# Feature sums moved from selector matmuls to a Vector reduction over the gathered rows, with a separate first-layer block for sums and dense inputs and even blocks of eight groups

A Trainium2 kernel in raw Bass, reviewed for correctness before it was run.

## The reference

~~~python
import numpy as np
import jax
import jax.numpy as jnp
def _softmax(x, axis=-1):
    return jax.nn.softmax(x, axis=axis)
def _gelu(x):
    return jax.nn.gelu(x, approximate=True)
def _silu(x):
    return jax.nn.silu(x)
def _sigmoid(x):
    return jax.nn.sigmoid(x)
def _layernorm(x, axis=-1, eps=1e-05):
    m = jnp.mean(x, axis=axis, keepdims=True)
    v = jnp.var(x, axis=axis, keepdims=True)
    return (x - m) / jnp.sqrt(v + eps)
def _scatter_add(tgt, idx, src, axis=0):
    return tgt.at[idx].add(src)
def _segment_sum(src, seg, n):
    return jax.ops.segment_sum(src, seg, n)
kernel_name = 'mk_dlrm_tower_d1_rec_r8_782db6'
def setup_inputs(seed: int=0):
    np.random.seed(seed)
    _w = jnp.asarray
    def _rec_inputs():
        import jax
        import jax.numpy as jnp
        _tk = jax.random.key(seed)
        dense_ctx = jax.random.normal(jax.random.fold_in(_tk, 190), (2048, 16), jnp.float32)
        ids = jnp.stack([jax.random.randint(jax.random.fold_in(_tk, 200 + f), (2048,), 0, v, jnp.int32) for f, v in enumerate([125000, 1000, 1000, 1250, 12500, 1000, 1250, 12500, 1250, 1000, 12500, 1250, 125000, 125000, 12500, 12500, 1000, 12500, 1000, 1250, 1000, 12500, 12500, 1250, 1000, 1250, 1000, 1000, 1000, 1250, 1000, 1250])], axis=1)
        tbl_0 = 0.05 * jax.random.normal(jax.random.fold_in(_tk, 500 + 0), (125000, 64), jnp.float32)
        tbl_1 = 0.05 * jax.random.normal(jax.random.fold_in(_tk, 500 + 1), (1000, 64), jnp.float32)
        tbl_2 = 0.05 * jax.random.normal(jax.random.fold_in(_tk, 500 + 2), (1000, 64), jnp.float32)
        tbl_3 = 0.05 * jax.random.normal(jax.random.fold_in(_tk, 500 + 3), (1250, 64), jnp.float32)
        tbl_4 = 0.05 * jax.random.normal(jax.random.fold_in(_tk, 500 + 4), (12500, 64), jnp.float32)
        tbl_5 = 0.05 * jax.random.normal(jax.random.fold_in(_tk, 500 + 5), (1000, 64), jnp.float32)
        tbl_6 = 0.05 * jax.random.normal(jax.random.fold_in(_tk, 500 + 6), (1250, 64), jnp.float32)
        tbl_7 = 0.05 * jax.random.normal(jax.random.fold_in(_tk, 500 + 7), (12500, 64), jnp.float32)
        tbl_8 = 0.05 * jax.random.normal(jax.random.fold_in(_tk, 500 + 8), (1250, 64), jnp.float32)
        tbl_9 = 0.05 * jax.random.normal(jax.random.fold_in(_tk, 500 + 9), (1000, 64), jnp.float32)
        tbl_10 = 0.05 * jax.random.normal(jax.random.fold_in(_tk, 500 + 10), (12500, 64), jnp.float32)
        tbl_11 = 0.05 * jax.random.normal(jax.random.fold_in(_tk, 500 + 11), (1250, 64), jnp.float32)
        tbl_12 = 0.05 * jax.random.normal(jax.random.fold_in(_tk, 500 + 12), (125000, 64), jnp.float32)
        tbl_13 = 0.05 * jax.random.normal(jax.random.fold_in(_tk, 500 + 13), (125000, 64), jnp.float32)
        tbl_14 = 0.05 * jax.random.normal(jax.random.fold_in(_tk, 500 + 14), (12500, 64), jnp.float32)
        tbl_15 = 0.05 * jax.random.normal(jax.random.fold_in(_tk, 500 + 15), (12500, 64), jnp.float32)
        tbl_16 = 0.05 * jax.random.normal(jax.random.fold_in(_tk, 500 + 16), (1000, 64), jnp.float32)
        tbl_17 = 0.05 * jax.random.normal(jax.random.fold_in(_tk, 500 + 17), (12500, 64), jnp.float32)
        tbl_18 = 0.05 * jax.random.normal(jax.random.fold_in(_tk, 500 + 18), (1000, 64), jnp.float32)
        tbl_19 = 0.05 * jax.random.normal(jax.random.fold_in(_tk, 500 + 19), (1250, 64), jnp.float32)
        tbl_20 = 0.05 * jax.random.normal(jax.random.fold_in(_tk, 500 + 20), (1000, 64), jnp.float32)
        tbl_21 = 0.05 * jax.random.normal(jax.random.fold_in(_tk, 500 + 21), (12500, 64), jnp.float32)
        tbl_22 = 0.05 * jax.random.normal(jax.random.fold_in(_tk, 500 + 22), (12500, 64), jnp.float32)
        tbl_23 = 0.05 * jax.random.normal(jax.random.fold_in(_tk, 500 + 23), (1250, 64), jnp.float32)
        tbl_24 = 0.05 * jax.random.normal(jax.random.fold_in(_tk, 500 + 24), (1000, 64), jnp.float32)
        tbl_25 = 0.05 * jax.random.normal(jax.random.fold_in(_tk, 500 + 25), (1250, 64), jnp.float32)
        tbl_26 = 0.05 * jax.random.normal(jax.random.fold_in(_tk, 500 + 26), (1000, 64), jnp.float32)
        tbl_27 = 0.05 * jax.random.normal(jax.random.fold_in(_tk, 500 + 27), (1000, 64), jnp.float32)
        tbl_28 = 0.05 * jax.random.normal(jax.random.fold_in(_tk, 500 + 28), (1000, 64), jnp.float32)
        tbl_29 = 0.05 * jax.random.normal(jax.random.fold_in(_tk, 500 + 29), (1250, 64), jnp.float32)
        tbl_30 = 0.05 * jax.random.normal(jax.random.fold_in(_tk, 500 + 30), (1000, 64), jnp.float32)
        tbl_31 = 0.05 * jax.random.normal(jax.random.fold_in(_tk, 500 + 31), (1250, 64), jnp.float32)
        _rk = jax.random.fold_in(_tk, 7)
        W_top1 = 0.0428746 * jax.random.normal(jax.random.fold_in(_tk, 801), (544, 512), jnp.float32)
        W_top2 = 0.0441942 * jax.random.normal(jax.random.fold_in(_tk, 802), (512, 256), jnp.float32)
        W_top3 = 0.0625 * jax.random.normal(jax.random.fold_in(_tk, 803), (256, 1), jnp.float32)
        b_top1 = jnp.zeros((512,), jnp.float32)
        b_top2 = jnp.zeros((256,), jnp.float32)
        return (dense_ctx, ids, tbl_0, tbl_1, tbl_2, tbl_3, tbl_4, tbl_5, tbl_6, tbl_7, tbl_8, tbl_9, tbl_10, tbl_11, tbl_12, tbl_13, tbl_14, tbl_15, tbl_16, tbl_17, tbl_18, tbl_19, tbl_20, tbl_21, tbl_22, tbl_23, tbl_24, tbl_25, tbl_26, tbl_27, tbl_28, tbl_29, tbl_30, tbl_31, W_top1, b_top1, W_top2, b_top2, W_top3)
    dense_ctx, ids, tbl_0, tbl_1, tbl_2, tbl_3, tbl_4, tbl_5, tbl_6, tbl_7, tbl_8, tbl_9, tbl_10, tbl_11, tbl_12, tbl_13, tbl_14, tbl_15, tbl_16, tbl_17, tbl_18, tbl_19, tbl_20, tbl_21, tbl_22, tbl_23, tbl_24, tbl_25, tbl_26, tbl_27, tbl_28, tbl_29, tbl_30, tbl_31, W_top1, b_top1, W_top2, b_top2, W_top3 = _rec_inputs()
    def _L0_rec_setup():
        import jax, jax.numpy as jnp
        import numpy as np
        B, F, D = (512, 32, 64)
        II, JJ = np.triu_indices(F, k=1)
        P = II.shape[0]
        key = jax.random.key(seed)
        kx, kk = jax.random.split(key)
        x = jax.random.normal(kx, (B, F, D), dtype=jnp.float32)
        kernels = jax.random.normal(kk, (P, D, D), dtype=jnp.float32) * 0.001
        return {'x': x, 'kernels': kernels}
    _L0_rec_all = _L0_rec_setup()
    _L0_rec_in = {k: v for k, v in _L0_rec_all.items() if k in ('kernels',)}
    del _L0_rec_all
    return {'dense_ctx': dense_ctx, 'ids': ids, 'tbl_0': tbl_0, 'tbl_1': tbl_1, 'tbl_2': tbl_2, 'tbl_3': tbl_3, 'tbl_4': tbl_4, 'tbl_5': tbl_5, 'tbl_6': tbl_6, 'tbl_7': tbl_7, 'tbl_8': tbl_8, 'tbl_9': tbl_9, 'tbl_10': tbl_10, 'tbl_11': tbl_11, 'tbl_12': tbl_12, 'tbl_13': tbl_13, 'tbl_14': tbl_14, 'tbl_15': tbl_15, 'tbl_16': tbl_16, 'tbl_17': tbl_17, 'tbl_18': tbl_18, 'tbl_19': tbl_19, 'tbl_20': tbl_20, 'tbl_21': tbl_21, 'tbl_22': tbl_22, 'tbl_23': tbl_23, 'tbl_24': tbl_24, 'tbl_25': tbl_25, 'tbl_26': tbl_26, 'tbl_27': tbl_27, 'tbl_28': tbl_28, 'tbl_29': tbl_29, 'tbl_30': tbl_30, 'tbl_31': tbl_31, 'W_top1': W_top1, 'b_top1': b_top1, 'W_top2': W_top2, 'b_top2': b_top2, 'W_top3': W_top3, 'L0_rec_kernels': _L0_rec_in['kernels']}
def reference(dense_ctx, ids, tbl_0, tbl_1, tbl_2, tbl_3, tbl_4, tbl_5, tbl_6, tbl_7, tbl_8, tbl_9, tbl_10, tbl_11, tbl_12, tbl_13, tbl_14, tbl_15, tbl_16, tbl_17, tbl_18, tbl_19, tbl_20, tbl_21, tbl_22, tbl_23, tbl_24, tbl_25, tbl_26, tbl_27, tbl_28, tbl_29, tbl_30, tbl_31, W_top1, b_top1, W_top2, b_top2, W_top3, L0_rec_kernels):
    import jax
    import jax.numpy as jnp
    def _L0_rec_ref(x, kernels):
        import jax, jax.numpy as jnp
        import numpy as np
        B, F, D = (512, 32, 64)
        II, JJ = np.triu_indices(F, k=1)
        P = II.shape[0]
        z = jnp.sum(x, axis=-1)
        xi = x[:, II, :]
        xj = x[:, JJ, :]
        outer = jnp.einsum('bpd,pde,bpe->bp', xi, kernels, xj)
        return jnp.concatenate([z, outer], axis=1)
    e = jnp.stack([tbl_0[ids[:, 0]], tbl_1[ids[:, 1]], tbl_2[ids[:, 2]], tbl_3[ids[:, 3]], tbl_4[ids[:, 4]], tbl_5[ids[:, 5]], tbl_6[ids[:, 6]], tbl_7[ids[:, 7]], tbl_8[ids[:, 8]], tbl_9[ids[:, 9]], tbl_10[ids[:, 10]], tbl_11[ids[:, 11]], tbl_12[ids[:, 12]], tbl_13[ids[:, 13]], tbl_14[ids[:, 14]], tbl_15[ids[:, 15]], tbl_16[ids[:, 16]], tbl_17[ids[:, 17]], tbl_18[ids[:, 18]], tbl_19[ids[:, 19]], tbl_20[ids[:, 20]], tbl_21[ids[:, 21]], tbl_22[ids[:, 22]], tbl_23[ids[:, 23]], tbl_24[ids[:, 24]], tbl_25[ids[:, 25]], tbl_26[ids[:, 26]], tbl_27[ids[:, 27]], tbl_28[ids[:, 28]], tbl_29[ids[:, 29]], tbl_30[ids[:, 30]], tbl_31[ids[:, 31]]], axis=1)
    z = _L0_rec_ref(e, L0_rec_kernels)
    z = z.reshape(z.shape[0], -1)
    h = jnp.concatenate([z, dense_ctx], axis=1)
    h = jnp.maximum(h @ W_top1 + b_top1, 0.0)
    h = jnp.maximum(h @ W_top2 + b_top2, 0.0)
    y = h @ W_top3
    return y
_drawn_inputs = setup_inputs
def setup_inputs(seed=0):
    import zlib
    import numpy as np
    out = dict(_drawn_inputs(seed))
    spreads = {'b_top1': (0.0, 0.1), 'b_top2': (0.0, 0.1)}
    factors = {'L0_rec_kernels': 64.0}
    for name, (base, spread) in spreads.items():
        noise = np.random.default_rng([zlib.crc32(name.encode()), seed]).standard_normal(out[name].shape)
        drawn = base * np.exp(spread * noise) if base else spread * noise
        out[name] = jnp.asarray(drawn.astype(out[name].dtype))
    for name, factor in factors.items():
        out[name] = (out[name] * factor).astype(out[name].dtype)
    return out
~~~

## The kernel before

This version passed the check below.

~~~python
from contextlib import ExitStack
import concourse.bass as bass
from concourse import mybir
B, F, D = 2048, 32, 64
DENSE, H1, H2 = 16, 512, 256
P = 128
NQ = 4
QB = B // NQ
TILES = QB // P
STAGES = F // 2
GATHERS = 2 * TILES
GR = 4
PR = 7
MR = 3
def pair_index(i, j):
    return i * F - i * (i + 1) // 2 + j - i - 1
DOUBLES = []
FIRST = []
for _a in range(STAGES):
    FIRST.append(len(DOUBLES))
    DOUBLES += [(_a, _a, _m, _m) for _m in range(_a)]
    if _a % 2:
        DOUBLES.append((_a - 1, _a, _a - 1, _a))
ND = len(DOUBLES)
GROUP = 4
NG = ND // GROUP
QUADS = ND // 2
BATCH = [[("u", 2 * g), ("u", 2 * g + 1)] for g in range(NG)]
for _s, _g in enumerate((19, 22, 27, 29)):
    BATCH[_g].append(("s", _s))
BLOCK_ENDS = [1, 9, 17, 24, 31]
BLOCK_OF = [sum(g > e for e in BLOCK_ENDS) for g in range(NG)]
NB = len(BLOCK_ENDS)
ROW = {}
for _b in range(NB):
    _all = [x for g in range(NG) if BLOCK_OF[g] == _b for x in BATCH[g]]
    assert len(_all) <= 16
    for _n, _x in enumerate(_all):
        ROW[_x] = (_b, _n, len(_all))
DENSE_ROW = 16
SUMS_UPTO = [sum(1 for h in range(g + 1) for k, _ in BATCH[h] if k == "s") for g in range(NG)]
K_LOADS = [4, 4, 8] + [16] * 7
K_OF = [n for n, size in enumerate(K_LOADS) for _ in range(size)]
BEFORE, AFTER = {}, {}
def group_of_stage(q, a):
    return 14 + 32 * (q - 1) + 2 * a
for _a in range(STAGES):
    _g = 0 if _a < 3 else min(FIRST[_a] // GROUP - (_a > 5), (4 * _a - 7) // 3)
    BEFORE.setdefault((0, _g), []).append(("x", 0, _a))
for _q in range(1, NQ):
    for _n in range(H1 // P):
        AFTER.setdefault((_q, 1 + 2 * _n), []).append(("h1", _q - 1, _n))
    for _n in range(H2 // P):
        AFTER.setdefault((_q, 9 + 2 * _n), []).append(("h2", _q - 1, _n))
    AFTER.setdefault((_q, 13), []).append(("y", _q - 1, 0))
    for _a in range(STAGES):
        AFTER.setdefault(divmod(group_of_stage(_q, _a), NG), []).append(("x", _q, _a))
ORDER = [e for q in range(NQ) for g in range(NG) for e in BEFORE.get((q, g), []) + AFTER.get((q, g), [])]
PLACE = {e: n for n, e in enumerate(ORDER)}
def z_slot(q, b):
    return NB if b == 0 and q % 2 else b
def dlrm_tower(nc, ids, tables, kmat, dense_t, w1, b1, w2, b2, w3, out):
    fp32, i32 = mybir.dt.float32, mybir.dt.int32
    ALU = mybir.AluOpType
    ACT = mybir.ActivationFunctionType
    ctx = ExitStack()
    with ctx:
        def sb(name, shape, dt=fp32):
            return ctx.enter_context(nc.sbuf_tensor(name, shape, dt))
        def pb(name, shape, dt=fp32):
            return ctx.enter_context(nc.psum_tensor(name, shape, dt))
        def sem(name):
            return ctx.enter_context(nc.semaphore(name))
        k_sb = sb("k_sb", [P, ND, P])
        x_t = sb("x_t", [P, 2, STAGES, QB])
        gathered = sb("gathered", [P, GR, TILES, 2, D])
        prod = sb("prod", [P, PR, 2, QB])
        z_sb = sb("z_sb", [P, NB + 1, QB])
        w1_sb = sb("w1_sb", [P, NB, H1])
        w2_sb = sb("w2_sb", [P, H1 // P, H2])
        h1_sb = sb("h1_sb", [P, H1 // P, QB])
        h2_sb = sb("h2_sb", [P, H2 // P, QB])
        y_sb = sb("y_sb", [1, QB])
        idx = sb("idx", [P, NQ * F * TILES], i32)
        ident = sb("ident", [P, P])
        sel = sb("sel", [P, 62])
        b1_sb = sb("b1_sb", [P, H1 // P])
        b2_sb = sb("b2_sb", [P, H2 // P])
        w3_sb = sb("w3_sb", [P, H2 // P])
        m_ps = pb("m_ps", [P, MR, 2, QB])
        acc = pb("acc", [P, QB])
        tr = pb("tr", [P, QB])
        zeroed = sem("zeroed")
        consts_ready = sem("consts_ready")
        sel_zeroed = sem("sel_zeroed")
        idx_loaded = sem("idx_loaded")
        k_loaded = [sem(f"k_loaded{n}") for n in range(len(K_LOADS))]
        small_loaded = sem("small_loaded")
        weights_loaded = sem("weights_loaded")
        dense_loaded = sem("dense_loaded")
        stage_gathered = [sem(f"stage_gathered{r}") for r in range(GR)]
        tr_filled = sem("tr_filled")
        tr_kept = sem("tr_kept")
        unit_done = sem("unit_done")
        prod_ready = sem("prod_ready")
        reduced = sem("reduced")
        summed = sem("summed")
        z_kept = sem("z_kept")
        h1_summed = sem("h1_summed")
        h1_ready = sem("h1_ready")
        h2_summed = sem("h2_summed")
        h2_ready = sem("h2_ready")
        y_summed = sem("y_summed")
        y_ready = sem("y_ready")
        y_stored = sem("y_stored")
        LAST = NQ - 1
        def place(what, q, n):
            return PLACE[what, q, n] + 1
        block = ctx.enter_context(nc.Block())
        @block.gpsimd
        def _(pool):
            nc.gpsimd.memset(ident[:], 0.0).then_inc(zeroed, 1)
            pool.wait_ge(zeroed, 1)
            nc.gpsimd.affine_select(out=ident[:], in_=ident[:], compare_op=ALU.not_equal, fill=1.0,
                                    base=0, pattern=[[-1, P]], channel_multiplier=1).then_inc(consts_ready, 1)
            pool.wait_ge(idx_loaded, 16)
            for G in range(NQ * STAGES):
                q, a = divmod(G, STAGES)
                if G >= GR:
                    pool.wait_ge(tr_filled, place("x", *divmod(G - GR, STAGES)))
                for n in range(GATHERS):
                    t, f = divmod(n, 2)
                    if q:
                        pool.wait_ge(prod_ready, GROUP * (group_of_stage(q, a) - 3) + n)
                    col = ((q * STAGES + a) * 2 + f) * TILES + t
                    nc.gpsimd.indirect_dma_start(
                        out=gathered[:, G % GR, t, f, :], out_offset=None, in_=tables[2 * (STAGES - 1 - a) + f],
                        in_offset=bass.IndirectOffsetOnAxis(ap=idx[:, col:col + 1], axis=0),
                    ).then_inc(stage_gathered[G % GR], 16)
        @block.sync
        def _(sp):
            sp.dma_start(idx[:], ids).then_inc(idx_loaded, 16)
            at = 0
            for n, size in enumerate(K_LOADS):
                sp.dma_start(k_sb[:, at:at + size, :], kmat[:, at * P:(at + size) * P].rearrange("p (d n) -> p d n", n=P)).then_inc(k_loaded[n], 16)
                at += size
            sp.dma_start(b1_sb[:], b1).then_inc(small_loaded, 16)
            sp.dma_start(b2_sb[:], b2).then_inc(small_loaded, 16)
            sp.dma_start(w3_sb[:], w3).then_inc(small_loaded, 16)
            sp.dma_start(w1_sb[:], w1.rearrange("(k p) n -> p k n", p=P)).then_inc(weights_loaded, 16)
            sp.dma_start(w2_sb[:], w2.rearrange("(k p) n -> p k n", p=P)).then_inc(weights_loaded, 16)
            for q in range(NQ):
                sp.wait_ge(z_kept, q * NB + 1)
                sp.dma_start(z_sb[DENSE_ROW:DENSE_ROW + DENSE, z_slot(q, 0), :],
                             dense_t[:, q * QB:(q + 1) * QB]).then_inc(dense_loaded, 16)
                if q:
                    sp.wait_ge(tr_kept, place("y", q - 1, 0))
                    sp.dma_start(out[:, (q - 1) * QB:q * QB], y_sb[:]).then_inc(y_stored, 16)
            sp.wait_ge(y_ready, 1)
            sp.dma_start(out[:, LAST * QB:NQ * QB], y_sb[:]).then_inc(y_stored, 16)
            sp.wait_ge(y_stored, 16 * NQ)
        @block.scalar
        def _(act):
            def keep_x(q, a):
                act.wait_ge(tr_filled, place("x", q, a))
                if q >= 2 and a == 0:
                    act.wait_ge(prod_ready, (q - 1) * ND)
                    act.wait_ge(reduced, (q - 1) * QUADS)
                    act.wait_ge(summed, (q - 1) * 4)
                nc.scalar.activation(x_t[:, q % 2, a, :], tr[:], ACT.Copy).then_inc(tr_kept, 1)
            def keep_h1(q, n):
                act.wait_ge(tr_filled, place("h1", q, n))
                nc.scalar.activation(h1_sb[:, n, :], tr[:], ACT.Relu, bias=b1_sb[:, n:n + 1]).then_inc(tr_kept, 1)
            def keep_h2(q, n):
                act.wait_ge(tr_filled, place("h2", q, n))
                nc.scalar.activation(h2_sb[:, n, :], tr[:], ACT.Relu, bias=b2_sb[:, n:n + 1]).then_inc(tr_kept, 1)
            def keep_y(q):
                act.wait_ge(tr_filled, place("y", q, 0))
                if q:
                    act.wait_ge(y_stored, 16 * q)
                nc.scalar.activation(y_sb[:], tr[0:1, :], ACT.Copy).then_inc(tr_kept, 1)
            def keep(what, q, n):
                if what == "x":
                    keep_x(q, n)
                elif what == "h1":
                    keep_h1(q, n)
                elif what == "h2":
                    keep_h2(q, n)
                else:
                    keep_y(q)
            def keep_z(q, g):
                b = BLOCK_OF[g]
                act.wait_ge(reduced, q * QUADS + 2 * (g + 1))
                if SUMS_UPTO[g]:
                    act.wait_ge(summed, q * 4 + SUMS_UPTO[g])
                nc.scalar.activation(z_sb[:, z_slot(q, b), :], acc[:], ACT.Copy).then_inc(z_kept, 1)
            act.wait_ge(small_loaded, 48)
            for q in range(NQ):
                for g in range(NG):
                    for what in BEFORE.get((q, g), ()):
                        keep(*what)
                    if g - 1 in BLOCK_ENDS:
                        keep_z(q, g - 1)
                    if g == 0 and q:
                        keep_z(q - 1, NG - 1)
                    for what in AFTER.get((q, g), ()):
                        keep(*what)
            keep_z(LAST, NG - 1)
            for n in range(H1 // P):
                act.wait_ge(h1_summed, n + 1)
                nc.scalar.activation(h1_sb[:, n, :], m_ps[:, n // 2, n % 2, :], ACT.Relu,
                                     bias=b1_sb[:, n:n + 1]).then_inc(h1_ready, 1)
            for n in range(H2 // P):
                act.wait_ge(h2_summed, n + 1)
                nc.scalar.activation(h2_sb[:, n, :], m_ps[:, 2, n, :], ACT.Relu,
                                     bias=b2_sb[:, n:n + 1]).then_inc(h2_ready, 1)
            act.wait_ge(y_summed, 1)
            act.wait_ge(y_stored, 16 * LAST)
            nc.scalar.activation(y_sb[:], tr[0:1, :], ACT.Copy).then_inc(y_ready, 1)
        @block.vector
        def _(dve):
            nc.vector.memset(sel[:], 0.0).then_inc(sel_zeroed, 1)
            dve.wait_ge(sel_zeroed, 1)
            nc.vector.memset(sel[0:D, 30:31], 1.0).then_inc(consts_ready, 1)
            nc.vector.memset(sel[D:P, 31:32], 1.0).then_inc(consts_ready, 1)
            for q in range(NQ):
                for d in range(ND):
                    p, (_, _, u0, u1) = q * ND + d, DOUBLES[d]
                    dve.wait_ge(unit_done, p + 1)
                    if p >= PR:
                        dve.wait_ge(reduced, (p - PR) // 2 + 1)
                    if u0 == u1:
                        other = x_t[:, q % 2, u0, :].unsqueeze(1).to_broadcast([P, 2, QB])
                    else:
                        other = x_t[:, q % 2, u0:u1 + 1, :]
                    nc.vector.tensor_tensor(prod[:, p % PR, :, :], m_ps[:, p % MR, :, :], other, ALU.mult).then_inc(prod_ready, 1)
        @block.tensor
        def _(pe):
            pe.wait_ge(consts_ready, 3)
            def free_tr(what, q, n):
                if PLACE[what, q, n]:
                    pe.wait_ge(tr_kept, PLACE[what, q, n])
            def transpose(q, a):
                G = q * STAGES + a
                pe.wait_ge(stage_gathered[G % GR], (G // GR + 1) * GATHERS * 16)
                free_tr("x", q, a)
                for t in range(TILES):
                    last = nc.tensor.transpose(tr[:, t * P:(t + 1) * P],
                                               gathered[:, G % GR, t, :, :].rearrange("p f d -> p (f d)"), ident[:])
                last.then_inc(tr_filled, 1)
            def layer1(q, n, to, done):
                for b in range(NB):
                    last = nc.tensor.matmul(to, w1_sb[:, b, n * P:(n + 1) * P], z_sb[:, z_slot(q, b), :],
                                            start=(b == 0), stop=(b == NB - 1))
                last.then_inc(done, 1)
            def layer2(n, to, done):
                for c in range(H1 // P):
                    last = nc.tensor.matmul(to, w2_sb[:, c, n * P:(n + 1) * P], h1_sb[:, c, :],
                                            start=(c == 0), stop=(c == H1 // P - 1))
                last.then_inc(done, 1)
            def layer3(to, done):
                for c in range(H2 // P):
                    last = nc.tensor.matmul(to, w3_sb[:, c:c + 1], h2_sb[:, c, :],
                                            start=(c == 0), stop=(c == H2 // P - 1))
                last.then_inc(done, 1)
            def fill(what, q, n):
                if what == "x":
                    transpose(q, n)
                    return
                free_tr(what, q, n)
                if what == "h1":
                    if n == 0:
                        pe.wait_ge(weights_loaded, 32)
                        pe.wait_ge(z_kept, (q + 1) * NB)
                        pe.wait_ge(dense_loaded, 16 * (q + 1))
                    layer1(q, n, tr[:], tr_filled)
                elif what == "h2":
                    pe.wait_ge(tr_kept, place("h1", q, H1 // P - 1))
                    layer2(n, tr[:], tr_filled)
                else:
                    pe.wait_ge(tr_kept, place("h2", q, H2 // P - 1))
                    layer3(tr[0:1, :], tr_filled)
            def multiply(q, d):
                p, (a0, a1, _, _) = q * ND + d, DOUBLES[d]
                if q == 0:
                    pe.wait_ge(k_loaded[K_OF[d]], 16)
                if d == 0 or a1 != DOUBLES[d - 1][1]:
                    pe.wait_ge(tr_kept, place("x", q, a1))
                if p >= MR:
                    pe.wait_ge(prod_ready, p - MR + 1)
                nc.tensor.matmul(m_ps[:, p % MR, 0, :], k_sb[0:D, d, :], x_t[0:D, q % 2, a0, :], start=True, stop=True)
                nc.tensor.matmul(m_ps[:, p % MR, 1, :], k_sb[D:P, d, :], x_t[D:P, q % 2, a1, :],
                                 start=True, stop=True).then_inc(unit_done, 1)
            def reduce(q, g):
                if g == 0 or g - 1 in BLOCK_ENDS:
                    done = q * NB + BLOCK_OF[g]
                    if done:
                        pe.wait_ge(z_kept, done)
                for kind, n in BATCH[g]:
                    b, row, rows = ROW[kind, n]
                    if kind == "u":
                        pe.wait_ge(prod_ready, q * ND + 2 * n + 2)
                    else:
                        pe.wait_ge(tr_kept, place("x", q, 4 * n + 3))
                    for c in range(4):
                        data = prod[:, (q * ND + 2 * n + c // 2) % PR, c % 2, :] if kind == "u" else x_t[:, q % 2, 4 * n + c, :]
                        last = nc.tensor.matmul(acc[c * 32:c * 32 + 32, :], sel[:, 30 - 2 * row:62 - 2 * row], data,
                                                start=(row == 0), stop=(row == rows - 1))
                    last.then_inc(reduced if kind == "u" else summed, 1)
            for q in range(NQ):
                for g in range(NG):
                    for what in BEFORE.get((q, g), ()):
                        fill(*what)
                    for d in range(GROUP * g, GROUP * (g + 1)):
                        multiply(q, d)
                    if g:
                        reduce(q, g - 1)
                    elif q:
                        reduce(q - 1, NG - 1)
                    for what in AFTER.get((q, g), ()):
                        fill(*what)
            reduce(LAST, NG - 1)
            pe.wait_ge(dense_loaded, 16 * NQ)
            pe.wait_ge(z_kept, NQ * NB)
            for n in range(H1 // P):
                layer1(LAST, n, m_ps[:, n // 2, n % 2, :], h1_summed)
            pe.wait_ge(h1_ready, H1 // P)
            for n in range(H2 // P):
                layer2(n, m_ps[:, 2, n, :], h2_summed)
            pe.wait_ge(h2_ready, H2 // P)
            pe.wait_ge(tr_kept, len(ORDER))
            layer3(tr[0:1, :], y_summed)
def kernel(**inputs):
    import numpy as np
    import concourse.bacc as bacc
    from concourse.bass_utils import run_bass_kernel_spmd
    ids = np.asarray(inputs["ids"])
    k_in = np.asarray(inputs["L0_rec_kernels"])
    w1_in = np.asarray(inputs["W_top1"])
    ids_l = ids.reshape(NQ, TILES, P, STAGES, 2)[:, :, :, ::-1, :].transpose(2, 0, 3, 4, 1)
    k_l = np.zeros((P, ND, P), k_in.dtype)
    w1_l = np.zeros((NB, P, H1), w1_in.dtype)
    for d, (a0, a1, u0, u1) in enumerate(DOUBLES):
        b, row, _ = ROW["u", d // 2]
        for half, (a, u) in enumerate(((a0, u0), (a1, u1))):
            i = 2 * (STAGES - 1 - a) + half
            for t in range(2):
                j = 2 * (STAGES - 1 - u) + t
                if i == j or (u0 != u1 and t == half):
                    continue
                p = pair_index(min(i, j), max(i, j))
                k_l[half * D:half * D + D, d, t * D:t * D + D] = k_in[p] if i < j else k_in[p].T
                w1_l[b, 32 * ((d % 2) * 2 + half) + 2 * row + t] = w1_in[F + p]
    for a in range(STAGES):
        b, row, _ = ROW["s", a // 4]
        for t in range(2):
            w1_l[b, 32 * (a % 4) + 2 * row + t] = w1_in[2 * (STAGES - 1 - a) + t]
    w1_l[0, DENSE_ROW:DENSE_ROW + DENSE] = w1_in[w1_in.shape[0] - DENSE:]
    arrays = {
        "ids": np.ascontiguousarray(ids_l).reshape(P, NQ * F * TILES),
        "kmat": k_l.reshape(P, ND * P),
        "dense_t": np.ascontiguousarray(np.asarray(inputs["dense_ctx"]).T),
        "w1": w1_l.reshape(NB * P, H1),
        "b1": np.ascontiguousarray(np.asarray(inputs["b_top1"]).reshape(H1 // P, P).T),
        "w2": np.ascontiguousarray(inputs["W_top2"]),
        "b2": np.ascontiguousarray(np.asarray(inputs["b_top2"]).reshape(H2 // P, P).T),
        "w3": np.ascontiguousarray(np.asarray(inputs["W_top3"]).reshape(H2 // P, P).T),
    }
    for f in range(F):
        arrays[f"tbl_{f}"] = np.ascontiguousarray(inputs[f"tbl_{f}"])
    nc = bacc.Bacc("TRN2", target_bir_lowering=False, num_devices=1)
    aps = {name: nc.dram_tensor(f"in_{name}", a.shape, mybir.dt.from_np(a.dtype), kind="ExternalInput").ap()
           for name, a in arrays.items()}
    out = nc.dram_tensor("out_y", (1, B), mybir.dt.float32, kind="ExternalOutput").ap()
    dlrm_tower(nc, aps["ids"], [aps[f"tbl_{f}"] for f in range(F)], aps["kmat"], aps["dense_t"],
               aps["w1"], aps["b1"], aps["w2"], aps["b2"], aps["w3"], out)
    r = run_bass_kernel_spmd(nc, [{f"in_{n}": a for n, a in arrays.items()}], core_ids=[0])
    return np.asarray(r.results[0]["out_y"]).reshape(B, 1)
~~~

## The change

The per-feature sums of the embeddings no longer pass through selector matmuls into the `acc` bank. VectorE reduces each gathered stage along its 64 columns into `z_nat`, TensorE transposes that once per quarter, and ScalarE keeps it in `z_sb[0:SUM_ROWS, NB]` next to the dense rows. The pair products then fill four equal blocks of eight groups, so the extra slot for block 0 and the irregular row tables disappear. The first layer becomes one 48-row matmul plus four full ones.

~~~diff
--- before.py
+++ after.py
@@ -24,22 +24,14 @@
 ND = len(DOUBLES)
 GROUP = 4
 NG = ND // GROUP
 QUADS = ND // 2
-BATCH = [[("u", 2 * g), ("u", 2 * g + 1)] for g in range(NG)]
-for _s, _g in enumerate((19, 22, 27, 29)):
-    BATCH[_g].append(("s", _s))
-BLOCK_ENDS = [1, 9, 17, 24, 31]
-BLOCK_OF = [sum(g > e for e in BLOCK_ENDS) for g in range(NG)]
-NB = len(BLOCK_ENDS)
-ROW = {}
-for _b in range(NB):
-    _all = [x for g in range(NG) if BLOCK_OF[g] == _b for x in BATCH[g]]
-    assert len(_all) <= 16
-    for _n, _x in enumerate(_all):
-        ROW[_x] = (_b, _n, len(_all))
-DENSE_ROW = 16
-SUMS_UPTO = [sum(1 for h in range(g + 1) for k, _ in BATCH[h] if k == "s") for g in range(NG)]
+GROUPS_OF_BLOCK = 8
+NB = NG // GROUPS_OF_BLOCK
+SUM_ROWS = F
+ZLAST = SUM_ROWS + DENSE
+def row_of(quad):
+    return quad // (2 * GROUPS_OF_BLOCK), quad % (2 * GROUPS_OF_BLOCK)
 K_LOADS = [4, 4, 8] + [16] * 7
 K_OF = [n for n, size in enumerate(K_LOADS) for _ in range(size)]
 BEFORE, AFTER = {}, {}
 def group_of_stage(q, a):
@@ -54,16 +46,17 @@
         AFTER.setdefault((_q, 9 + 2 * _n), []).append(("h2", _q - 1, _n))
     AFTER.setdefault((_q, 13), []).append(("y", _q - 1, 0))
     for _a in range(STAGES):
         AFTER.setdefault(divmod(group_of_stage(_q, _a), NG), []).append(("x", _q, _a))
+    AFTER.setdefault((_q, 15), []).append(("s", _q, 0))
+AFTER.setdefault((0, NG - 1), []).append(("s", 0, 0))
 ORDER = [e for q in range(NQ) for g in range(NG) for e in BEFORE.get((q, g), []) + AFTER.get((q, g), [])]
 PLACE = {e: n for n, e in enumerate(ORDER)}
-def z_slot(q, b):
-    return NB if b == 0 and q % 2 else b
 def dlrm_tower(nc, ids, tables, kmat, dense_t, w1, b1, w2, b2, w3, out):
     fp32, i32 = mybir.dt.float32, mybir.dt.int32
     ALU = mybir.AluOpType
     ACT = mybir.ActivationFunctionType
+    AX = mybir.AxisListType
     ctx = ExitStack()
     with ctx:
         def sb(name, shape, dt=fp32):
             return ctx.enter_context(nc.sbuf_tensor(name, shape, dt))
@@ -75,9 +68,10 @@
         x_t = sb("x_t", [P, 2, STAGES, QB])
         gathered = sb("gathered", [P, GR, TILES, 2, D])
         prod = sb("prod", [P, PR, 2, QB])
         z_sb = sb("z_sb", [P, NB + 1, QB])
-        w1_sb = sb("w1_sb", [P, NB, H1])
+        z_nat = sb("z_nat", [P, 2, TILES, SUM_ROWS])
+        w1_sb = sb("w1_sb", [P, NB + 1, H1])
         w2_sb = sb("w2_sb", [P, H1 // P, H2])
         h1_sb = sb("h1_sb", [P, H1 // P, QB])
         h2_sb = sb("h2_sb", [P, H2 // P, QB])
         y_sb = sb("y_sb", [1, QB])
@@ -103,9 +97,9 @@
         tr_kept = sem("tr_kept")
         unit_done = sem("unit_done")
         prod_ready = sem("prod_ready")
         reduced = sem("reduced")
-        summed = sem("summed")
+        x_summed = sem("x_summed")
         z_kept = sem("z_kept")
         h1_summed = sem("h1_summed")
         h1_ready = sem("h1_ready")
         h2_summed = sem("h2_summed")
@@ -127,8 +121,9 @@
             for G in range(NQ * STAGES):
                 q, a = divmod(G, STAGES)
                 if G >= GR:
                     pool.wait_ge(tr_filled, place("x", *divmod(G - GR, STAGES)))
+                    pool.wait_ge(x_summed, G - GR + 1)
                 for n in range(GATHERS):
                     t, f = divmod(n, 2)
                     if q:
                         pool.wait_ge(prod_ready, GROUP * (group_of_stage(q, a) - 3) + n)
@@ -149,11 +144,11 @@
             sp.dma_start(w3_sb[:], w3).then_inc(small_loaded, 16)
             sp.dma_start(w1_sb[:], w1.rearrange("(k p) n -> p k n", p=P)).then_inc(weights_loaded, 16)
             sp.dma_start(w2_sb[:], w2.rearrange("(k p) n -> p k n", p=P)).then_inc(weights_loaded, 16)
             for q in range(NQ):
-                sp.wait_ge(z_kept, q * NB + 1)
-                sp.dma_start(z_sb[DENSE_ROW:DENSE_ROW + DENSE, z_slot(q, 0), :],
-                             dense_t[:, q * QB:(q + 1) * QB]).then_inc(dense_loaded, 16)
+                if q:
+                    sp.wait_ge(tr_kept, place("h1", q - 1, H1 // P - 1))
+                sp.dma_start(z_sb[SUM_ROWS:ZLAST, NB, :], dense_t[:, q * QB:(q + 1) * QB]).then_inc(dense_loaded, 16)
                 if q:
                     sp.wait_ge(tr_kept, place("y", q - 1, 0))
                     sp.dma_start(out[:, (q - 1) * QB:q * QB], y_sb[:]).then_inc(y_stored, 16)
             sp.wait_ge(y_ready, 1)
@@ -165,9 +160,8 @@
                 act.wait_ge(tr_filled, place("x", q, a))
                 if q >= 2 and a == 0:
                     act.wait_ge(prod_ready, (q - 1) * ND)
                     act.wait_ge(reduced, (q - 1) * QUADS)
-                    act.wait_ge(summed, (q - 1) * 4)
                 nc.scalar.activation(x_t[:, q % 2, a, :], tr[:], ACT.Copy).then_inc(tr_kept, 1)
             def keep_h1(q, n):
                 act.wait_ge(tr_filled, place("h1", q, n))
                 nc.scalar.activation(h1_sb[:, n, :], tr[:], ACT.Relu, bias=b1_sb[:, n:n + 1]).then_inc(tr_kept, 1)
@@ -178,35 +172,37 @@
                 act.wait_ge(tr_filled, place("y", q, 0))
                 if q:
                     act.wait_ge(y_stored, 16 * q)
                 nc.scalar.activation(y_sb[:], tr[0:1, :], ACT.Copy).then_inc(tr_kept, 1)
+            def keep_sums(q):
+                act.wait_ge(tr_filled, place("s", q, 0))
+                nc.scalar.activation(z_sb[0:SUM_ROWS, NB, :], tr[0:SUM_ROWS, :], ACT.Copy).then_inc(tr_kept, 1)
             def keep(what, q, n):
                 if what == "x":
                     keep_x(q, n)
+                elif what == "s":
+                    keep_sums(q)
                 elif what == "h1":
                     keep_h1(q, n)
                 elif what == "h2":
                     keep_h2(q, n)
                 else:
                     keep_y(q)
-            def keep_z(q, g):
-                b = BLOCK_OF[g]
-                act.wait_ge(reduced, q * QUADS + 2 * (g + 1))
-                if SUMS_UPTO[g]:
-                    act.wait_ge(summed, q * 4 + SUMS_UPTO[g])
-                nc.scalar.activation(z_sb[:, z_slot(q, b), :], acc[:], ACT.Copy).then_inc(z_kept, 1)
+            def keep_z(q, b):
+                act.wait_ge(reduced, q * QUADS + 2 * GROUPS_OF_BLOCK * (b + 1))
+                nc.scalar.activation(z_sb[:, b, :], acc[:], ACT.Copy).then_inc(z_kept, 1)
             act.wait_ge(small_loaded, 48)
             for q in range(NQ):
                 for g in range(NG):
                     for what in BEFORE.get((q, g), ()):
                         keep(*what)
-                    if g - 1 in BLOCK_ENDS:
-                        keep_z(q, g - 1)
+                    if g and g % GROUPS_OF_BLOCK == 0:
+                        keep_z(q, g // GROUPS_OF_BLOCK - 1)
                     if g == 0 and q:
-                        keep_z(q - 1, NG - 1)
+                        keep_z(q - 1, NB - 1)
                     for what in AFTER.get((q, g), ()):
                         keep(*what)
-            keep_z(LAST, NG - 1)
+            keep_z(LAST, NB - 1)
             for n in range(H1 // P):
                 act.wait_ge(h1_summed, n + 1)
                 nc.scalar.activation(h1_sb[:, n, :], m_ps[:, n // 2, n % 2, :], ACT.Relu,
                                      bias=b1_sb[:, n:n + 1]).then_inc(h1_ready, 1)
@@ -222,19 +218,35 @@
             nc.vector.memset(sel[:], 0.0).then_inc(sel_zeroed, 1)
             dve.wait_ge(sel_zeroed, 1)
             nc.vector.memset(sel[0:D, 30:31], 1.0).then_inc(consts_ready, 1)
             nc.vector.memset(sel[D:P, 31:32], 1.0).then_inc(consts_ready, 1)
+            def sum_x(q, a):
+                G = q * STAGES + a
+                dve.wait_ge(stage_gathered[G % GR], (G // GR + 1) * GATHERS * 16)
+                if q >= 2 and a == 0:
+                    dve.wait_ge(tr_filled, place("s", q - 2, 0))
+                nc.vector.tensor_reduce(z_nat[:, q % 2, :, 2 * a:2 * a + 2], gathered[:, G % GR, :, :, :],
+                                        axis=AX.X, op=ALU.add).then_inc(x_summed, 1)
+            def product(q, d):
+                p, (_, _, u0, u1) = q * ND + d, DOUBLES[d]
+                dve.wait_ge(unit_done, p + 1)
+                if p >= PR:
+                    dve.wait_ge(reduced, (p - PR) // 2 + 1)
+                if u0 == u1:
+                    other = x_t[:, q % 2, u0, :].unsqueeze(1).to_broadcast([P, 2, QB])
+                else:
+                    other = x_t[:, q % 2, u0:u1 + 1, :]
+                nc.vector.tensor_tensor(prod[:, p % PR, :, :], m_ps[:, p % MR, :, :], other, ALU.mult).then_inc(prod_ready, 1)
             for q in range(NQ):
-                for d in range(ND):
-                    p, (_, _, u0, u1) = q * ND + d, DOUBLES[d]
-                    dve.wait_ge(unit_done, p + 1)
-                    if p >= PR:
-                        dve.wait_ge(reduced, (p - PR) // 2 + 1)
-                    if u0 == u1:
-                        other = x_t[:, q % 2, u0, :].unsqueeze(1).to_broadcast([P, 2, QB])
-                    else:
-                        other = x_t[:, q % 2, u0:u1 + 1, :]
-                    nc.vector.tensor_tensor(prod[:, p % PR, :, :], m_ps[:, p % MR, :, :], other, ALU.mult).then_inc(prod_ready, 1)
+                for g in range(NG):
+                    for what, h, n in BEFORE.get((q, g), ()):
+                        if what == "x":
+                            sum_x(h, n)
+                    for d in range(GROUP * g, GROUP * (g + 1)):
+                        product(q, d)
+                    for what, h, n in AFTER.get((q, g), ()):
+                        if what == "x":
+                            sum_x(h, n)
         @block.tensor
         def _(pe):
             pe.wait_ge(consts_ready, 3)
             def free_tr(what, q, n):
@@ -247,12 +259,18 @@
                 for t in range(TILES):
                     last = nc.tensor.transpose(tr[:, t * P:(t + 1) * P],
                                                gathered[:, G % GR, t, :, :].rearrange("p f d -> p (f d)"), ident[:])
                 last.then_inc(tr_filled, 1)
-            def layer1(q, n, to, done):
+            def sums(q):
+                pe.wait_ge(x_summed, (q + 1) * STAGES)
+                for t in range(TILES):
+                    last = nc.tensor.transpose(tr[0:SUM_ROWS, t * P:(t + 1) * P], z_nat[:, q % 2, t, :], ident[:])
+                last.then_inc(tr_filled, 1)
+            def layer1(n, to, done):
+                nc.tensor.matmul(to, w1_sb[0:ZLAST, NB, n * P:(n + 1) * P], z_sb[0:ZLAST, NB, :], start=True, stop=False)
                 for b in range(NB):
-                    last = nc.tensor.matmul(to, w1_sb[:, b, n * P:(n + 1) * P], z_sb[:, z_slot(q, b), :],
-                                            start=(b == 0), stop=(b == NB - 1))
+                    last = nc.tensor.matmul(to, w1_sb[:, b, n * P:(n + 1) * P], z_sb[:, b, :],
+                                            start=False, stop=(b == NB - 1))
                 last.then_inc(done, 1)
             def layer2(n, to, done):
                 for c in range(H1 // P):
                     last = nc.tensor.matmul(to, w2_sb[:, c, n * P:(n + 1) * P], h1_sb[:, c, :],
@@ -267,14 +285,16 @@
                 if what == "x":
                     transpose(q, n)
                     return
                 free_tr(what, q, n)
-                if what == "h1":
+                if what == "s":
+                    sums(q)
+                elif what == "h1":
                     if n == 0:
                         pe.wait_ge(weights_loaded, 32)
                         pe.wait_ge(z_kept, (q + 1) * NB)
                         pe.wait_ge(dense_loaded, 16 * (q + 1))
-                    layer1(q, n, tr[:], tr_filled)
+                    layer1(n, tr[:], tr_filled)
                 elif what == "h2":
                     pe.wait_ge(tr_kept, place("h1", q, H1 // P - 1))
                     layer2(n, tr[:], tr_filled)
                 else:
@@ -291,23 +311,18 @@
                 nc.tensor.matmul(m_ps[:, p % MR, 0, :], k_sb[0:D, d, :], x_t[0:D, q % 2, a0, :], start=True, stop=True)
                 nc.tensor.matmul(m_ps[:, p % MR, 1, :], k_sb[D:P, d, :], x_t[D:P, q % 2, a1, :],
                                  start=True, stop=True).then_inc(unit_done, 1)
             def reduce(q, g):
-                if g == 0 or g - 1 in BLOCK_ENDS:
-                    done = q * NB + BLOCK_OF[g]
-                    if done:
-                        pe.wait_ge(z_kept, done)
-                for kind, n in BATCH[g]:
-                    b, row, rows = ROW[kind, n]
-                    if kind == "u":
-                        pe.wait_ge(prod_ready, q * ND + 2 * n + 2)
-                    else:
-                        pe.wait_ge(tr_kept, place("x", q, 4 * n + 3))
+                if g % GROUPS_OF_BLOCK == 0 and (q or g):
+                    pe.wait_ge(z_kept, q * NB + g // GROUPS_OF_BLOCK)
+                for n in (2 * g, 2 * g + 1):
+                    _, row = row_of(n)
+                    pe.wait_ge(prod_ready, q * ND + 2 * n + 2)
                     for c in range(4):
-                        data = prod[:, (q * ND + 2 * n + c // 2) % PR, c % 2, :] if kind == "u" else x_t[:, q % 2, 4 * n + c, :]
-                        last = nc.tensor.matmul(acc[c * 32:c * 32 + 32, :], sel[:, 30 - 2 * row:62 - 2 * row], data,
-                                                start=(row == 0), stop=(row == rows - 1))
-                    last.then_inc(reduced if kind == "u" else summed, 1)
+                        last = nc.tensor.matmul(acc[c * 32:c * 32 + 32, :], sel[:, 30 - 2 * row:62 - 2 * row],
+                                                prod[:, (q * ND + 2 * n + c // 2) % PR, c % 2, :],
+                                                start=(row == 0), stop=(row == 2 * GROUPS_OF_BLOCK - 1))
+                    last.then_inc(reduced, 1)
             for q in range(NQ):
                 for g in range(NG):
                     for what in BEFORE.get((q, g), ()):
                         fill(*what)
@@ -322,9 +337,9 @@
             reduce(LAST, NG - 1)
             pe.wait_ge(dense_loaded, 16 * NQ)
             pe.wait_ge(z_kept, NQ * NB)
             for n in range(H1 // P):
-                layer1(LAST, n, m_ps[:, n // 2, n % 2, :], h1_summed)
+                layer1(n, m_ps[:, n // 2, n % 2, :], h1_summed)
             pe.wait_ge(h1_ready, H1 // P)
             for n in range(H2 // P):
                 layer2(n, m_ps[:, 2, n, :], h2_summed)
             pe.wait_ge(h2_ready, H2 // P)
@@ -338,11 +353,11 @@
     k_in = np.asarray(inputs["L0_rec_kernels"])
     w1_in = np.asarray(inputs["W_top1"])
     ids_l = ids.reshape(NQ, TILES, P, STAGES, 2)[:, :, :, ::-1, :].transpose(2, 0, 3, 4, 1)
     k_l = np.zeros((P, ND, P), k_in.dtype)
-    w1_l = np.zeros((NB, P, H1), w1_in.dtype)
+    w1_l = np.zeros((NB + 1, P, H1), w1_in.dtype)
     for d, (a0, a1, u0, u1) in enumerate(DOUBLES):
-        b, row, _ = ROW["u", d // 2]
+        b, row = row_of(d // 2)
         for half, (a, u) in enumerate(((a0, u0), (a1, u1))):
             i = 2 * (STAGES - 1 - a) + half
             for t in range(2):
                 j = 2 * (STAGES - 1 - u) + t
@@ -350,18 +365,16 @@
                     continue
                 p = pair_index(min(i, j), max(i, j))
                 k_l[half * D:half * D + D, d, t * D:t * D + D] = k_in[p] if i < j else k_in[p].T
                 w1_l[b, 32 * ((d % 2) * 2 + half) + 2 * row + t] = w1_in[F + p]
-    for a in range(STAGES):
-        b, row, _ = ROW["s", a // 4]
-        for t in range(2):
-            w1_l[b, 32 * (a % 4) + 2 * row + t] = w1_in[2 * (STAGES - 1 - a) + t]
-    w1_l[0, DENSE_ROW:DENSE_ROW + DENSE] = w1_in[w1_in.shape[0] - DENSE:]
+    for f in range(F):
+        w1_l[NB, F - 2 - 2 * (f // 2) + f % 2] = w1_in[f]
+    w1_l[NB, SUM_ROWS:ZLAST] = w1_in[w1_in.shape[0] - DENSE:]
     arrays = {
         "ids": np.ascontiguousarray(ids_l).reshape(P, NQ * F * TILES),
         "kmat": k_l.reshape(P, ND * P),
         "dense_t": np.ascontiguousarray(np.asarray(inputs["dense_ctx"]).T),
-        "w1": w1_l.reshape(NB * P, H1),
+        "w1": w1_l.reshape((NB + 1) * P, H1),
         "b1": np.ascontiguousarray(np.asarray(inputs["b_top1"]).reshape(H1 // P, P).T),
         "w2": np.ascontiguousarray(inputs["W_top2"]),
         "b2": np.ascontiguousarray(np.asarray(inputs["b_top2"]).reshape(H2 // P, P).T),
         "w3": np.ascontiguousarray(np.asarray(inputs["W_top3"]).reshape(H2 // P, P).T),
~~~

## The check

The check is the build for the chip, then a run in the instruction-level simulator with its race detector on. The run must end, and the outputs must be finite and agree with the reference within bounds. The ways it can end:

A. it passes
B. a data race: two accesses to the same memory (SBUF, PSUM or DRAM) that nothing orders, a PSUM bank conflict among them
C. a semaphore race: a wait that different increments can meet, or an increment or clear that is not ordered with a wait and can change what the wait sees
D. deadlock or hang: instructions wait on each other for ever, whether the build finds the cycle, the simulator stops, or the run times out
E. NaN or inf turns up in an output or on the way
F. wrong values: finite, but they differ from the reference by more than the check allows
G. a read of memory that was never written or still holds another tile's data, or an access out of bounds
H. the build refuses the kernel: no space, an operand or instruction that the hardware rules do not allow, or a check of the builder such as low-precision accumulation
I. the chip stops the program with an error

## The review, before the run

**Space and shapes.** `z_sb` shrinks from 6 to 5 slots and `z_nat` adds 1 KiB, so SBUF use falls below that of the passing version. PSUM is still 6 + 1 + 1 banks. The reduction takes [128,4,2,64] to [128,4,2] in fp32. The transpose of [128,32] gives [32,128]. All of these are legal.

**Layout.** Column `2a+h` of `z_nat` holds feature `2(15-a)+h`. `F - 2 - 2 * (f // 2) + f % 2` is the inverse. The dense weights sit at rows 32..47, matching the DMA. Each quad maps to block `n//16`, row `n%16`, on host and device alike.

**`acc` and `z_kept`.** Eight groups give 16 `reduced` increments, which is what `keep_z` awaits. `reduce` waits for `q * NB + g // GROUPS_OF_BLOCK` before restarting the bank. `z_sb` block 0 of the next quarter is written after its group 7 is reduced. TensorE reaches that after the layer-1 fills at groups 1, 3, 5 and 7, so dropping `z_slot` is safe.

**Sums slot and dense rows.** Sums for q≥1 are filled at group 15, after the previous quarter's layer 1. The dense DMA waits for `place("h1", q - 1, H1 // P - 1)`. Layer 1 sees the sums through `free_tr`, or at the end through the final `z_kept`. Safe.

**`z_nat`.** For quarter 0, `x_summed >= 16` alone would not prove stage 15 summed. TensorE at group 31 has already waited for `prod_ready` near 125, which follows every quarter-0 sum in VectorE order. Later quarters have returned to stage order by then. Reuse waits for `place("s", q - 2, 0)`. Safe.

**`x_t`.** Its only readers now are the multiplies and products, and `prod_ready` covers both. Removing `summed` is safe.

**`gathered`, the doubtful place.** Pool writes slot `G % 4`. TensorE and VectorE read it. Release to the next gather is by `tr_filled, place("x", ...)` for TensorE and by `pool.wait_ge(x_summed, G - GR + 1)` for VectorE. The second wait assumes that sums happen in order of G, but VectorE follows BEFORE/AFTER order.

- Quarter-0 stages 12, 13, 14 and 15 sit before groups 13, 15, 16 and 17.
- Quarter-1 stages 0, 1 and 2 sit after groups 14, 16 and 18.
- So the sums run G = 0..12, 16, 13, 14, 17, 15, 18.

The 14th increment is therefore G=16, not G=13. Gather G=17 writes slot 1, which holds G=13, and waits only for `x_summed >= 14`. That can be met before `sum_x(0, 13)` has run.

The other Pool waits do not close the gap:

- `tr_filled` for x(0,13) comes from TensorE, which through group 14 needs `prod_ready` of at most 57.
- Pool's own `prod_ready` wait is `4*(16-3)+n` = 52..59. VectorE reaches `sum_x(0, 13)` only after the 60th product.

All eight DMAs of G=17 are thus unordered with the VectorE read of slot 1. The same holds for G=18 against G=14 (waits 60..67, where only 65 and above proves the sum done), and for the first DMA of G=19 against G=15 (68, where 69 is needed).

The old `tr_filled` wait was immune because `place("x", ...)` looks up the true position. The new wait uses a bare G count. `sum_x` would need its own position table, or the stages would have to be summed in G order.

**Deadlock.** Each sum waits for a gather whose `prod_ready` need is at most 4g−5. Its slot predecessors come earlier on both readers. No cycle.

**Semaphores.** G=17 is issued only after TensorE saw `stage_gathered[1]` at 512, so its increments cannot help to meet VectorE's wait for 512. A strict checker might still complain that the two are unordered.

Least trust: `pool.wait_ge(x_summed, G - GR + 1)` for G = 17..19. VectorE may well read in time, so values could come out right, but nothing orders the accesses.

A 4%, B 86%, C 5%, D 1%, E 0%, F 1%, G 1%, H 2%, I 0%

Forecast: B.

## The result

The version failed with a data race.

~~~text
RaceCondition: Single-core race (core 0)
WRITE(gathered) without proper synchronization with prior op READ(gathered) which is DVE instruction #78, but this WRITE is only synchronized with DVE instructions through #77. The current op is SDMA packets on SWDGE queue 0 (qPoolDynamic) engines 0,1,2,3,4,5,6,7,8,9,10,11,12,13,14,15 (#136 on engine 0).
Prior Instruction I-2574 : DVE TensorReduce wait:S[stage_gathered1]>=512 out=[dt.float32@z_nat_set+26:[[256, 128], [32, 4], [1, 2]]] in=[dt.float32@gathered_set+512:[[2048, 128], [64, 8], [1, 64]]] op=AluOpType.add axis=AxisListType.X  update:S[x_summed]++1
Current Instruction I-505 :  PL DMACopy out=[dt.float32@gathered_set+512:[[2048, 128], [1, 64]]] in=[dt.float32@in_tbl_28_set:[[64, 1000], [1, 64]], dt.int32@idx_set+136:[[512, 128], [1, 1]], R[Pool_last_index_503]] queue=qPoolDynamic mode=Copy oob_is_err=True cce_op=AluOpType.bypass single_packet=False ant_dge_precooked=False  update:S[stage_gathered1]+=16
~~~

## The repair

A later version passed the same check. Against the failing version:

~~~diff
--- before.py
+++ after.py
@@ -35,7 +35,7 @@
 K_OF = [n for n, size in enumerate(K_LOADS) for _ in range(size)]
 BEFORE, AFTER = {}, {}
 def group_of_stage(q, a):
-    return 14 + 32 * (q - 1) + 2 * a
+    return 18 + 32 * (q - 1) + 2 * a
 for _a in range(STAGES):
     _g = 0 if _a < 3 else min(FIRST[_a] // GROUP - (_a > 5), (4 * _a - 7) // 3)
     BEFORE.setdefault((0, _g), []).append(("x", 0, _a))
@@ -47,7 +47,7 @@
     AFTER.setdefault((_q, 13), []).append(("y", _q - 1, 0))
     for _a in range(STAGES):
         AFTER.setdefault(divmod(group_of_stage(_q, _a), NG), []).append(("x", _q, _a))
-    AFTER.setdefault((_q, 15), []).append(("s", _q, 0))
+    AFTER.setdefault((_q, 18), []).append(("s", _q, 0))
 AFTER.setdefault((0, NG - 1), []).append(("s", 0, 0))
 ORDER = [e for q in range(NQ) for g in range(NG) for e in BEFORE.get((q, g), []) + AFTER.get((q, g), [])]
 PLACE = {e: n for n, e in enumerate(ORDER)}
~~~

## Which parts matter

Each of these was run through the same check:

- only the part of the repair at lines 38 to 38 (from `return 14 + 32 * (q - 1) + 2 * a`) of the failing version: deadlocked ("DeadlockException: Deadlock detected! / simulate(): machine quiescent with 43 timeline(s) still parked — deadlock: /   core 0 I-1034: parked on SemWait { wait: SyncWait { sync_type: semaphore, id: 124, ant_name: Some("prod_ready"), wait_mode: sem_ge_imm, wait_value: Some(193), wait_reg: None }, receive_overhead_ns: 8 }")
- only the part of the repair at lines 50 to 50 (from `AFTER.setdefault((_q, 15), []).append(("s", _q, 0))`) of the failing version: failed with a data race, as before

## Why

**The fault.** Gather G writes slot `G % GR` of `gathered` again. VectorE's read of that slot is meant to be covered by `pool.wait_ge(x_summed, G - GR + 1)`. A count of G - GR + 1 proves that sum G - GR is done if VectorE sums the stages in order of G. It does not do so, because `sum_x` is called in BEFORE/AFTER order.

**The order in numbers.** Quarter-0 stages 13, 14 and 15 stand before groups 15, 16 and 17. With `return 14 + 32 * (q - 1) + 2 * a`, quarter-1 stages 0, 1 and 2 stand after groups 14, 16 and 18. VectorE therefore sums G = 0..12, 16, 13, 14, 17, 15, 18. The 14th increment of `x_summed` comes from G=16.

**The message, decoded.**
- The read waits for `stage_gathered1` >= 512 and writes `z_nat` at 26 = 2·13. That is `sum_x(0, 13)`, reading slot 1.
- The write goes to `gathered` + 512, which is slot 1. It uses `idx` column 136 = 17·8 and table 28 = 2·(15 − 1). That is the first DMA of G=17.
- G=17 waits for `x_summed` >= 14. Three memsets, 60 products and 14 sums make 77 VectorE instructions (counted from 1, waits left out). This fits "only synchronized with DVE instructions through #77", and `sum_x(0, 13)` is #78.
- Pool's `prod_ready` waits for G=17 are 52..59, and the read stands after the 60th product. The `tr_filled` wait brings in only what TensorE had seen, a `prod_ready` of 57.

**The repair.** With 18 in place of 14, quarter-1 stage 0 stands after group 18, behind stage 15 before group 17. Later quarters stay in order too: stage 15 of quarter 1 is after its group 16, and stage 0 of quarter 2 is after group 18. Increment n of `x_summed` now comes from sum n − 1, so the unchanged wait is true. The `prod_ready` waits for G=17 also rise to 68 and up, past the 60 products that precede the read. This is a cure, not a silenced check.

**Line 50 alone** leaves the race. VectorE skips "s" entries, so moving them does not change the order of sums.

**Line 38 alone** deadlocks, because stage 15 of quarter 1 moves to group 16 while its "s" entry stays at group 15.
- On TensorE, `sums(1)` in group 15 stands before the multiplies of group 16. It waits for `x_summed` >= 32, and 31 sums have been made.
- On VectorE, the products of group 16 stand before `sum_x(1, 15)`. They wait for `unit_done` 193, which TensorE has yet to give.

The printed wait for `prod_ready` 193 fits Pool at G=32, n=5, since 4·(50 − 3) + 5 = 193. TensorE's own wait for 193 belongs to d=67 of quarter 1, which lies beyond the point where it is stuck. Pool is thus a bystander, by inference from the arithmetic.

So line 38 removes the race, and line 50 keeps the sums transpose behind the last sum it needs. Both are required.

**Not settled.** By the counts, the first five DMAs of G=18 against G=14 and the first DMA of G=19 against G=15 were also unordered, but the tool stopped at the first pair. Whether the values would have differed was not shown. Keeping 14 and waiting on each sum's true position in VectorE's order should also work (not run).

## On a chip

It could do harm: if rows of G=17 landed before the reduction read slot 1, quarter 0's sums for features 4 and 5 would silently take rows of tables 28 and 29. The code gives no order, and the Trainium skill's page "DMA: Bandwidth & Descriptors" says that DMA engines do not wait on semaphores themselves, so nothing later holds the write back. For G=17 the reduction is VectorE's next instruction and its data has arrived, so the window is narrow; no run shows whether it would be hit.

## The review in hindsight

The review was right in letter, buffer and instruction pair. The deciding step was to ask which event makes the 14th increment: "The 14th increment is therefore G=16, not G=13." It got there by working out the BEFORE/AFTER groups as numbers and writing down VectorE's sum order, instead of taking `G - GR + 1` as a position.

It then closed the other ways out. Pool's own `prod_ready` waits end at 59, where 61 would be needed to prove the sum done, and TensorE's view ends at 57. The tool's #77 and #78 agree with that order.

It also named summing "in G order" as one remedy, and the repair reaches that order by moving the schedule. No real flaw shows in the steps that the runs test. Its further pairs, G=18 and G=19, follow from the same arithmetic but were not reported by the tool.

## What to carry to other kernels

A partial count on a semaphore does not by itself prove that a particular item is done: that item must come no later than that count in the order in which the increments are made. When a new reader is hung on an existing schedule, write out its order across the seam between two outer trips, where entries of the next trip may overtake those of the last. A wait that looks up the true position in the incrementing engine's own order takes such interleaving into account, and a bare index does not. When schedule entries are moved to restore the order, move what depends on them too: here one half of the repair deadlocked and the other half left the race.
